# A change to a kernel

A Trainium2 kernel in raw Bass. Each change is traced through the code before it is run; then its result is given, and at the end why.

## The inputs

From the reference program:

~~~python
kernel_name = 'mk_flamingo_gated_d4_seqx_r8_6d53f1'
~~~

The reference program's inputs, by name, type and shape:

~~~text
x: float32 [16, 256, 128]
ctx_1024: float32 [16, 64, 128]
mask_Bx1xSxS2_ik1: int32 [16, 1, 256, 64]
g_xattn: float32 [4]
g_ffn: float32 [4]
L0_xattn_WQ: float32 [16, 128, 64]
L0_xattn_WK: float32 [16, 128, 64]
L0_xattn_WV: float32 [16, 128, 64]
L0_xattn_WO: float32 [1024, 128]
L0_ffn_weight: float32 [128, 128]
L0_ffn_bias: float32 [128]
L0_ffn_delta_w: float32 [128, 4]
L0_ffn_delta_act: float32 [1]
L1_xattn_Wv: float32 [8, 8]
L1_xattn_Wk: float32 [8, 8]
L1_xattn_Wq: float32 [8, 8]
L1_ffn_proj: float32 [128, 16]
L1_ffn_C1: float32 [16, 64]
L1_ffn_Win1: float32 [129, 64]
L1_ffn_Wout1: float32 [512, 64]
L1_ffn_C2: float32 [16, 64]
L1_ffn_Win2: float32 [513, 64]
L1_ffn_Wout2: float32 [128, 64]
L2_xattn_w_sim: float32 [384]
L2_xattn_b_sim: float32 [1]
L2_xattn_W_qv: float32 [512, 128]
L2_xattn_b_qv: float32 [128]
L2_ffn_input_ids: int32 [2, 64]
L2_ffn_gate_w: float32 [16, 128]
L2_ffn_gate_b: float32 [16]
L2_ffn_w13: float32 [16, 128, 128]
L2_ffn_w2: float32 [16, 128, 64]
L2_ffn_w13_s: float32 [128, 128]
L2_ffn_w2_s: float32 [128, 64]
L3_xattn_Wq: float32 [128, 128]
L3_xattn_bq: float32 [128]
L3_xattn_Wk: float32 [128, 128]
L3_xattn_bk: float32 [128]
L3_xattn_Wv: float32 [128, 128]
L3_xattn_bv: float32 [128]
L3_xattn_Wp: float32 [128, 128]
L3_xattn_bp: float32 [128]
L3_ffn_Wg: float32 [128, 8]
L3_ffn_W_in: float32 [8, 128, 512]
L3_ffn_W_out: float32 [8, 256, 128]
~~~

## The kernel

This version passes the check below. Parts that the changes do not touch are left out, as marked.

~~~python
import concourse.bass as bass
from concourse import mybir
from contextlib import ExitStack
class Steps:
    def __init__(self, eng, sem):
        self.eng, self.sem, self.n, self.base = eng, sem, 0, 0
    def __call__(self, ins):
        ins.then_inc(self.sem, 1)
        self.n += 1
        self.eng.wait_ge(self.sem, self.base + self.n)
    def loop(self, start, end, per, body):
        before = self.n
# ... lines 13 to 17 left out
def flamingo_stack(nc, A, out):
    f32, bf16, i32, u32 = mybir.dt.float32, mybir.dt.bfloat16, mybir.dt.int32, mybir.dt.uint32
    ALU, ACT, AX = mybir.AluOpType, mybir.ActivationFunctionType, mybir.AxisListType
    MUL, ADD, SUB, MAX, MIN = ALU.mult, ALU.add, ALU.subtract, ALU.max, ALU.min
    ds = bass.ds
    B, S, D, T = 16, 256, 128, 64
    NT = B * S // 128
# ... lines 25 to 38 left out
    with ctx:
# ... lines 40 to 48 left out
        mean, rstd = sb("mean", [128, NT]), sb("rstd", [128, NT])
        lnt = sb("lnt", [128, 4, NT])
# ... lines 51 to 56 left out
        xn = sb("xn", [128, 2, TPG, D])
# ... lines 58 to 100 left out
        g_built, stats_ready = sem("g_built"), sem("stats_ready")
        biased, masked = sem("biased"), sem("masked")
        layer_done = sem("layer_done")
        class Att:
            def __init__(self):
                self.xn, self.xT, self.xT_evac = sem("att_xn"), sem("att_xT"), sem("att_xT_evac")
# ... lines 107 to 111 left out
        class Narrow:
            def __init__(self):
                self.xn, self.xT, self.xT_evac = sem("n_xn"), sem("n_xT"), sem("n_xT_evac")
# ... lines 115 to 122 left out
        class Front:
            def __init__(self):
                self.xn, self.xT, self.xT_evac = sem("front_xn"), sem("front_xT"), sem("front_xT_evac")
# ... lines 126 to 142 left out
        m = type("L2Attention", (), {name: sem(f"m_{name}") for name in (
            "g2", "rb", "rb_evac", "u", "u_evac", "xn", "xT", "xT_evac", "s", "max", "sub", "exp", "normed", "pT", "pT_evac",
# ... lines 145 to 150 left out
        F2S = {"xn": 3, "xT": NG - FA, "xT_evac": NG - FA, "lg": NG - FA, "lg_evac": NG - FA}
# ... lines 152 to 155 left out
        T3, F3S = NG, {"xn": NG + 3, "xT": 2 * NG - FA, "xT_evac": 2 * NG - FA, "lg": 2 * NG - FA}
# ... lines 157 to 232 left out
        mx83, ix83 = scratch(big_b, 2560, 128, NT, 8), scratch(big_b, 2816, 128, NT, 8).bitcast(u32)
        onehot = big_b[:, 3072:3328].bitcast(bf16).rearrange("p (k e t) -> p k e t", k=TOP3, e=NE3)
        idx2, slots3 = scratch(big_b, 3328, 128, TOP3, NT), scratch(big_b, 3392, 128, TOP3, NT).bitcast(i32)
        rank = scratch(big_b, 3456, 128, TOP3 * NE3 * TPG + NE3)
        kept, place = scratch(big_b, 3528, 128, TOP3, NE3, TPG), scratch(big_b, 3592, 128, TOP3, NE3, TPG)
        room, origin = scratch(big_b, 3656, 128, TOP3, NE3), scratch(big_b, 3672, 128, TOP3, NE3)
        counts = big_b[:, 3688:3704].bitcast(bf16).rearrange("p (n c) -> p n c", n=2)
        packed = scratch(big_b, 3704, 128, TOP3, TPG)
        token, slot_no = scratch(big_b, 3712, 128, NT).bitcast(i32), scratch(big_b, 3744, 128, ST3).bitcast(i32)
        slot_f, numbers3 = scratch(big_b, 3754, 128, ST3), scratch(big_b, 3764, 128, NE3, ST3).bitcast(i32)
        second, gate3 = scratch(big_b, 3844, 128, NE3, ST3), scratch(big_b, 3924, 128, TOP3, NT)
        deviation, var3, tmp3 = (lnt[:, k] for k in range(3))
        spread3 = lnt[:, 1]
        PX = D + NE3
        TURNED_AT, PROJECTED_AT = [6] * (B - 2) + [5, 4], [6] * (B - 1) + [5]
        wp3T, gate_bias = scratch(att, 2600, 128, 2, D), wp3x[:, PX:PX + NE3]
        pr, small3 = scratch(att, 0, 128, NT, NE3 + TOP3), scratch(att, 384, 128, 8, TOP3, NT)
        limits = scratch(att, 896, 128, NE3, NT)
        slot_var, slot_root, slot_tmp, slot_shift = (scratch(att, 1920 + 80 * k, 128, NE3, ST3) for k in range(4))
        mask_int = big_a[:, 0:B * S].bitcast(i32)
        notmask = big_a[:, B * S:B * S * 3 // 2].bitcast(bf16).rearrange("p (b s) -> p b s", b=B)
# ... lines 254 to 259 stand in the diff
        keys_mid = (xnT[:, 1], xn[:, 1].rearrange("p j d -> p (j d)"))
        KEY_BANKS = tuple(range(8)) + (6, 0, 1, 2, 3, 7, 4, 5) + tuple((7, 4, 5)[n % 3] for n in range(H + 4))
        zs, dz, ztmp, s1, s2, et1, et2, scan0 = (scratch(big_a, 512 * k, 128, NT, E1) for k in range(8))
        small = scratch(big_a, 4096, 128, 8, NT)
        a4, aT = scratch(big_a, 4352, 128, TPG, 128), scratch(big_a, 4864, 48, GW)
        g1s, g2s, z1s, z2s = (scratch(big_a, 5376 + 512 * k, 128, GW) for k in range(4))
        estats = scratch(big_a, 7424, 128, NT, 6)
        hT = scratch(big_a, 8192, 128, 4, GW)
        block = ctx.enter_context(nc.Block())
        w0 = big_b[:, 0:4 * 16 * 128].rearrange("p (w h d) -> p w h d", w=4, h=H)
        wqT, wkT, wvT, wo = (w0[0:64, k] for k in range(4))
        wqkT = big_b[:, 4 * 2048:5 * 2048].rearrange("p (h d) -> p h d", h=H)
        g0 = big_a[:, :].rearrange("p (b n) -> p b n", b=B)
        g1, g3 = (store[:, 0:B * HT // 2].rearrange("p (b n) -> p b n", b=B) for store in (big_b, big_a))
        @block.sync
        def _(sp):
            for dst, src in ((wkT, "wkT0"), (wqT, "wqT0")):
                sp.dma_start(dst, A[src]).then_inc(dma_wqk, 16)
            for dst, src in ((wvT, "wvT0"), (wo, "wo0")):
                sp.dma_start(dst, A[src]).then_inc(dma_wvo, 16)
            sp.dma_start(ctxT[:, :], A["ctxT"]).then_inc(dma_ctx, 16)
            sp.dma_start(x[:, 0:TPG, :], A["x"][:, 0:TPG, :]).then_inc(dma_x_first, 16)
# ... lines 282 to 359 left out
        def _(pe):
# ... lines 361 to 408 left out
            def attention0(s, G):
                def to_features(b):
# ... lines 411 to 419 left out
                    mm.then_inc(s.xT, 1)
# ... lines 421 to 523 left out
            def narrow_attention(L, s, G, down2=None):
                wide, t0 = L == 3, 0 if L == 1 else B
                def feat(b):
                    return qT[:, b % 2] if wide else xnT[:, (b + 1) % 2, 0:S]
                def to_features(b):
                    pe.wait_ge(s.xn, t0 + b + 1)
                    if b and not wide:
                        pe.wait_ge(s.xT_evac, t0 + b)
# ... lines 532 to 542 left out
                    mm.then_inc(s.xT, 1)
                def queries(b):
                    pe.wait_ge(s.xT_evac, t0 + b + 1)
                    dst = bank[7][:, S:2 * S] if b < 2 else bank[6][:, 0:S]
                    nc.tensor.matmul(dst, wblk[:, 1], xnT[:, b % 2, 0:S], start=True, stop=True).then_inc(s.q, 1)
                def natural(b, j):
                    pe.wait_ge(s.q_evac if wide else s.xT_evac, b + 1)
                    if b or j:
                        pe.wait_ge(s.free, 2 * t0 + 2 * b + j)
                    if b and j == 0 and wide:
                        pe.wait_ge(s.nmT_evac, t0 + b)
                        pe.wait_ge(s.v_evac, t0 + b)
# ... lines 555 to 565 left out
                def turned(b):
                    if b:
                        pe.wait_ge(s.exp, 2 * t0 + 2 * b)
# ... lines 569 to 582 left out
                def maxima_transposes(b):
                    pe.wait_ge(s.split, t0 + b + 1)
# ... lines 585 to 594 left out
                def shift(b):
                    pe.wait_ge(s.nmT_evac, t0 + b + 1)
# ... lines 597 to 602 left out
                def values(b):
                    if wide:
                        pe.wait_ge(s.free, 2 * t0 + 2 * b + 2)
# ... lines 606 to 614 left out
                def weighted(b):
                    pe.wait_ge(s.v_evac, t0 + b + 1)
                    if b:
                        pe.wait_ge(s.y, t0 + b)
                    pe.wait_ge(s.exp, 2 * t0 + 2 * b + 2)
# ... lines 620 to 624 left out
                def output_tokens(b):
                    pe.wait_ge(s.o_evac, t0 + b + 1)
# ... lines 627 to 631 left out
                def output_features(b):
                    pe.wait_ge(s.y, t0 + b + 1)
# ... lines 634 to 762 left out
            def quantised_ffn():
# ... lines 764 to 768 left out
                def attention_features():
# ... lines 770 to 772 left out
                    mm.then_inc(narrow.xT, 1)
# ... lines 774 to 806 left out
            def mumoe(features_s, similarities):
# ... lines 808 to 812 left out
                def features(g):
# ... lines 814 to 825 left out
                    mm.then_inc(front_sems.xT, 1)
# ... lines 827 to 918 left out
            def similarity_steps():
                def features(g):
# ... lines 921 to 923 left out
                    mm.then_inc(m.xT, 1)
# ... lines 925 to 1038 left out
            def experts2(similarity_turns):
                def features(g):
                    pe.wait_ge(front_sems.xn, F2S["xn"] + g + 1)
# ... lines 1042 to 1047 left out
                    mm.then_inc(front_sems.xT, 1)
# ... lines 1049 to 1101 left out
            def experts3():
                chunks = CHUNKS3
                def features(q):
# ... lines 1105 to 1112 left out
                    mm.then_inc(m.xT, 1)
# ... lines 1114 to 1168 left out
        def _(act):
# ... lines 1170 to 1190 left out
            def exp2_deltas():
                act.wait_ge(dma_late, 8 * 16)
                nc.scalar.activation(deltas[:, :], deltas[:, :], ACT.Tanh, scale=4.0).then_inc(tables_done, 1)
                act.wait_ge(tables_done, 2)
                nc.scalar.activation(deltas[:, :], deltas[:, :], ACT.Exp, scale=0.5 * 0.6931471805599453).then_inc(tables_done, 1)
            def ffn_norms(g):
# ... lines 1197 to 1199 left out
                for j in range(TPG):
                    t = TPG * g + j
                    ins = nc.scalar.activation(unrounded[:, g % 2, j], x[:, t], ACT.Identity, bias=lnt[:, 2, t:t + 1],
                                               scale=rstd[:, t:t + 1])
# ... lines 1204 to 1207 left out
            def masks(k):
# ... lines 1209 to 1212 left out
                nc.scalar.activation(notmask.rearrange("p b s -> p (b s)")[:, part], big_a[:, part], ACT.Relu,
                                     scale=-1.0, bias=1.0).then_inc(masked, 1)
            def attention0(s):
                scale = 64 ** -0.5
                def norms(b):
                    act.wait_ge(s.ready, 1 if 2 * b < TPG else 2)
                    if b:
                        act.wait_ge(s.xT, b)
                    for j in range(2):
                        t = 2 * b + j
                        ins = nc.scalar.activation(xn[:, 0, j], x[:, t], ACT.Identity, bias=lnt[:, 2, t:t + 1],
                                                   scale=rstd[:, t:t + 1])
                    ins.then_inc(s.xn, 1)
                def feature_evac(b):
                    act.wait_ge(s.xT, b + 1)
# ... lines 1228 to 1234 left out
                def exponentials(b):
                    act.wait_ge(s.shifted, b + 1)
                    for j in range(2):
                        for h in range(2):
                            nc.scalar.activation(probs[:, j, h * 512:(h + 1) * 512], bank[2 * j + h][:, :],
                                                 ACT.Exp, scale=scale).then_inc(s.exp, 1)
# ... lines 1241 to 1246 left out
                norms(0)
# ... lines 1248 to 1252 left out
                norms(1)
# ... lines 1254 to 1268 left out
                for b in range(B):
# ... lines 1270 to 1275 left out
                    if b + 2 < B:
                        norms(b + 2)
                    if b == 1:
                        weights_evac()
                    if b > 2 and b % 2:
                        ffn_norms((b - 3) // 2)
                    if b > 7 and b % 2 == 0:
                        masks((b - 8) // 2)
                    if b > 4:
                        half_evac(*divmod(b - 5, 2))
                    turned_evac(b, 0)
                    turned_evac(b, 1)
                    if b + 2 < B:
                        feature_evac(b + 2)
                    turned_evac(b, 2)
                    if b + 1 < B:
                        maxima_evac(b + 1)
                    turned_evac(b, 3)
            def narrow_attention(L, s, scale):
                wide, t0 = L == 3, 0 if L == 1 else B
                def feature_evac(b):
                    act.wait_ge(s.xT, t0 + b + 1)
                    cp = nc.scalar.copy(xnT[:, (b if wide else b + 1) % 2, 0:S], bank[7 if wide and b < 2 else 6][:, 0:S])
                    if b >= B - AHEAD and not wide:
# ... lines 1300 to 1305 stand in the diff
                                         bias=colb[:, COL_BQ:COL_BQ + 1]).then_inc(s.q_evac, 1)
                def maxima_evac(b):
                    act.wait_ge(s.nmT, t0 + b + 1)
                    nmT = bank[4][:, 0:128] if wide else bank[6][:, S:S + 128]
                    cp = nc.scalar.copy(msplitT[:, :], nmT.bitcast(bf16))
                    if not wide and b + 1 >= B - AHEAD and b + 1 < B:
                        cp = nc.scalar.copy(lg[:, b + 1 - (B - AHEAD), 0:E1], bank[6][:, 3 * 128:3 * 128 + E1])
                    cp.then_inc(s.nmT_evac, 1)
                def exponentials(b):
                    act.wait_ge(s.shifted, t0 + b + 1)
                    for half in range(2):
                        nc.scalar.activation(pT[:, 2 * half:2 * half + 2].rearrange("p i c s -> p (i c s)"),
                                             psum[:, 1024 * half:1024 * (half + 1)], ACT.Exp, scale=scale).then_inc(s.exp, 1)
                def output_evac(b):
                    act.wait_ge(s.o, t0 + b + 1)
                    nc.scalar.copy(oF.rearrange("p c s -> p (c s)"), bank[7]).then_inc(s.o_evac, 1)
                def turned_evac(b):
                    act.wait_ge(s.yT, b + 1)
                    nc.scalar.copy(xnT[:, 1, S:2 * S], bank[TURNED_AT[b]][:, S:2 * S]).then_inc(s.yT_evac, 1)
                for b in range(2):
                    if b or wide:
                        feature_evac(b)
                    if b == 0:
                        nc.scalar.activation(warm[:, 1:2], ones[0:1, 0:1], ACT.Exp)
                    if wide:
                        query_evac(b)
                maxima_evac(0)
                if wide:
                    act.wait_ge(e.down, NC2 * NG)
                for b in range(B):
                    exponentials(b)
                    if b + 2 < B and not wide:
                        feature_evac(b + 2)
                    if wide and b == B - 1:
                        turned_evac(b - 1)
# ... lines 1341 to 1346 stand in the diff
                    if b + 1 < B:
                        maxima_evac(b + 1)
                if wide:
                    turned_evac(B - 1)
                    act.wait_ge(k3.softmax, 1)
                    nc.scalar.activation(pr, pr, ACT.Exp).then_inc(k3.softmax, 1)
            def similarity_row():
                for n in range(2):
                    act.wait_ge(m.rb, n + 1)
                    nc.scalar.activation(rb[:, n * 512:(n + 1) * 512], bank[3 + n][0:96, :], ACT.Identity,
                                         bias=colb[0:96, COL_BSIM:COL_BSIM + 1]).then_inc(m.rb_evac, 1)
            def similarity_values(n):
                act.wait_ge(m.u, n + 1)
                nc.scalar.copy(u2[:, 4 * n:4 * n + 4], bank[5 + n][:, :].rearrange("p (g d) -> p g d", g=4)) \
                    .then_inc(m.u_evac, 1)
            def quantised_ffn():
                half_evac(HALVED - 1, 1)
                similarity_row()
                similarity_values(0)
                similarity_values(1)
                ffn_norms(NG - 1)
                act.wait_ge(q_xT, turned_to(NG - 2))
                nc.scalar.copy(xnT[:, 0], bank[0][:, :]).then_inc(q_xT_evac, 1)
                act.wait_ge(narrow.xT, 1)
# ... lines 1371 to 1373 left out
            def mumoe(first_similar):
                def norms(g):
                    act.wait_ge(front_sems.xT, max(g - FA - 1, 1))
                    for j in range(TPG):
                        t = TPG * g + j
                        ins = nc.scalar.activation(xn[:, g % 2, j], x[:, t], ACT.Identity, bias=lnt[:, 2, t:t + 1],
                                                   scale=rstd[:, t:t + 1])
                    ins.then_inc(front_sems.xn, 1)
# ... lines 1382 to 1387 left out
                def feature_evac(g):
                    act.wait_ge(front_sems.xT, g - FA + 1)
# ... lines 1390 to 1422 left out
                norms(FA + 1)
                norms(FA + 2)
# ... lines 1425 to 1428 left out
                norms(FA + 3)
# ... lines 1430 to 1445 left out
            def layer3_keys(n):
                act.wait_ge(keys_mm, (5, 7)[n])
                nc.scalar.activation(khat[:, n * 512:(n + 1) * 512], bank[(5, 7)[n]][:, :], ACT.Identity,
                                     bias=colb[:, COL_BK:COL_BK + 1]).then_inc(keys_evac, 1)
# ... lines 1450 to 1453 left out
            def layer3_products():
                act.wait_ge(keys_mm, 8)
                act.wait_ge(tables_done, 1)
                nc.scalar.activation(wp3x[:, D:PX + NE3], bank[7][:, 0:2 * NE3], ACT.Copy, scale=tg[:, 3:4]).then_inc(keys_evac, 1)
            def similar_features(g):
                act.wait_ge(m.xT, g + 1)
                nc.scalar.copy(xnT[:, g % 2], bank[0][:, :]).then_inc(m.xT_evac, 1)
            def similarity_attention():
                nc.scalar.activation(warm[:, 3:4], ones[0:1, 0:1], ACT.Exp)
                for g in range(NG):
# ... lines 1464 to 1466 left out
                    nc.scalar.activation(ew, bank[6][0:2, 0:S], ACT.Exp, bias=mrow[:, 0:1],
# ... lines 1468 to 1479 left out
            def experts2():
                def features(g):
                    act.wait_ge(front_sems.xT, F2S["xT"] + g + 1)
# ... lines 1483 to 1510 left out
            def experts3():
                chunks = CHUNKS3
                def norms(q):
                    ex, i, n = chunks[q]
                    act.wait_ge(k3.root, LOAD_OF[q] + 1)
                    for j in range(i, i + n):
                        ins = nc.scalar.activation(xs[:, ex, j, 0:D], xs[:, ex, j, 0:D], ACT.Identity,
                                                   bias=slot_shift[:, ex, j:j + 1], scale=slot_root[:, ex, j:j + 1])
                    ins.then_inc(k3.normed, 1)
                def features(q):
                    w = chunks[q][2] * 128
                    act.wait_ge(m.xT, T3 + q + 1)
# ... lines 1523 to 1536 left out
                norms(1)
# ... lines 1538 to 1540 left out
                norms(2)
                for q in range(1, len(chunks)):
                    if q + 2 < len(chunks):
                        norms(q + 2)
# ... lines 1545 to 1548 left out
                for g in range(NG):
                    returned, earlier = dma_return[g]
                    act.wait_ge(returned, earlier + 16 * TOP3)
                    for k in (0, 1) if g in SCALED_GROUPS else (1,):
                        for t in range(TPG * g, TPG * g + TPG):
                            row = yt[:, k, t * D:(t + 1) * D]
                            ins = nc.scalar.activation(row, row, ACT.Copy, scale=gate3[:, k, t:t + 1])
                    ins.then_inc(k3.scaled, 1)
                for g in SCALED_LAST:
                    returned, earlier = dma_return[g]
                    act.wait_ge(returned, earlier + 16 * TOP3 + 16)
                    for t in range(TPG * g, TPG * g + TPG):
                        row = y_last[:, t * D:(t + 1) * D]
                        ins = nc.scalar.activation(row, row, ACT.Copy, scale=gate_last[:, 0, t:t + 1])
# ... lines 1563 to 1576 left out
        def _(pool):
# ... lines 1578 to 1581 left out
                                            khat[:, ds(b * T, T)].unsqueeze(1).broadcast_to([128, H // 2, T]),
                                            head8[:, :].unsqueeze(2).broadcast_to([128, H // 2, T]), MUL).then_inc(g_built, 1)
            def similarity_rows(part):
                rounded = lambda rows: nc.gpsimd.tensor_copy(rb3[rows], rb[rows])
                remainder = lambda rows: nc.gpsimd.tensor_tensor(rb[rows], rb[rows], rb3[rows], SUB)
                middle, low = slice(32, 64), slice(64, 96)
                if part == 0:
                    pool.wait_ge(m.rb_evac, 2)
                    step(rounded(slice(0, 96)))
                elif part == 1:
                    step(remainder(middle))
                    step(rounded(middle))
                elif part == 2:
                    step(remainder(low))
                    step(rounded(low))
                else:
                    step(remainder(low))
                    step(rounded(low))
                    pool.drain().then_inc(m.g2, 1)
            def attention_norms(n, s):
                t0 = (n - 1) * B
# ... lines 1603 to 1609 stand in the diff
                    if n == 1 and 2 * b == 2 * TPG:
                        pool.wait_ge(stats_ready, 1)
                    if n == 1 and b in (B - AHEAD, B - AHEAD + TPG):
                        first = b - (B - AHEAD)
                        pool.wait_ge(s.split, first // 2 + 5)
                        moments_and_roots(slice(first, first + TPG))
                    if n == 1 and b >= B - AHEAD:
# ... lines 1617 to 1628 stand in the diff
                    if n == 2:
                        pool.wait_ge(s.xn, t0 + b + 1)
                        tiles = x[:, 2 * b:2 * b + 2, :]
                        nc.gpsimd.tensor_tensor(tiles, tiles, pbias3[:, :].unsqueeze(1).broadcast_to([128, 2, D]),
                                                ADD).then_inc(biased, 1)
                        if b == 3:
                            row_numbers()
                        if b > 5:
                            to_slots(b - 6, 0)
                            to_slots(b - 6, 1)
            def similarity_keys():
                for k in range(3):
                    bias_k = colb[32 * k:32 * k + 32, COL_BSIM:COL_BSIM + 1]
                    step(nc.gpsimd.tensor_tensor(bias_k, bias_k, ident[32 * k:32 * k + 32, 32 * k:32 * k + 1], MUL))
                step(nc.gpsimd.memset(w2x, 0.0))
                nc.gpsimd.tensor_copy(w2x[:, :, 0:1], colb[:, COL_W2:COL_W2 + 1].unsqueeze(1).broadcast_to([128, 3, 1])) \
                    .then_inc(m.g2, 1)
                nc.gpsimd.tensor_scalar(g2, ctxT[:, :], colb[:, COL_W3:COL_W3 + 1], colb[:, COL_W1:COL_W1 + 1],
                                        MUL, ADD).then_inc(m.g2, 1)
            def moments_and_roots(tiles):
                me, ve, mo, vo = (stats[:, tiles, k] for k in (1, 2, 4, 5))
                apart, spread, square, v = (lnt[:, k, tiles] for k in range(4))
                mu, r, tt, ts = mean[:, tiles], rstd[:, tiles], nc.gpsimd.tensor_tensor, nc.gpsimd.tensor_scalar
                step(tt(apart, me, mo, SUB))
# ... lines 1653 to 1665 left out
            def statistics0(g):
                tiles = slice(TPG * g, TPG * g + TPG)
                shift = lnt[:, 2, tiles]
                pool.wait_ge(att_sems.normed, 4 * g + 5)
                moments_and_roots(tiles)
                step(nc.gpsimd.tensor_tensor(shift, mean[:, tiles], rstd[:, tiles], MUL))
                nc.gpsimd.tensor_scalar(shift, shift, -1.0, None, MUL).then_inc(att_sems.ready, 1)
            def norm_ahead(t, dst):
                return nc.gpsimd.tensor_scalar(dst, x[:, t], mean[:, t:t + 1], rstd[:, t:t + 1], SUB, MUL)
# ... lines 1675 to 1702 left out
            def quantised_ffn():
                rescaled(NG - 2)
                pool.wait_ge(att_sems.ready, readied(NG - 1))
                for j in range(2):
                    ins = nc.gpsimd.tensor_scalar(xn[:, 0, j], x[:, j], mean[:, j:j + 1], rstd[:, j:j + 1], SUB, MUL)
# ... lines 1708 to 1710 left out
            def mumoe():
# ... lines 1712 to 1714 left out
                def norms(g):
                    pool.wait_ge(front_sems.xT, g - FA - 1)
                    for j in range(TPG):
                        t = TPG * g + j
                        ins = nc.gpsimd.tensor_scalar(xn[:, g % 2, j], x[:, t], mean[:, t:t + 1], rstd[:, t:t + 1], SUB, MUL)
                    ins.then_inc(r_xn, 1)
                def squares(q):
# ... lines 1722 to 1724 left out
                    step(nc.gpsimd.tensor_tensor(over, lg[:, tiles], small[:, 4, tiles].unsqueeze(2).broadcast_to(
                        [128, NT // 4, E1]), SUB))
# ... lines 1727 to 1739 left out
                norms(NG - 2)
                norms(NG - 1)
# ... lines 1742 to 1746 left out
            def similarity_norms():
                pool.wait_ge(stats_ready, 4)
                pool.wait_ge(front_sems.xT, NG - FA)
                for g in range(NG):
                    if g > 1:
                        pool.wait_ge(m.hc, g - 1)
                    if TPG * g == FIRST_SIMILAR:
                        pool.wait_ge(stats_ready, 5)
                    for j in range(TPG):
                        t = TPG * g + j
                        ins = nc.gpsimd.tensor_scalar(xn[:, g % 2, j], x[:, t], mean[:, t:t + 1], rstd[:, t:t + 1], SUB, MUL)
                    ins.then_inc(m.xn, 1)
            def norms_and_keys():
                def norms(g):
                    if g > 1:
                        pool.wait_ge(front_sems.xT, F2S["xT"] + g - 1)
                    for j in range(TPG):
                        t = TPG * g + j
                        ins = nc.gpsimd.tensor_scalar(xn[:, g % 2, j], x[:, t], mean[:, t:t + 1], rstd[:, t:t + 1], SUB, MUL)
                    ins.then_inc(front_sems.xn, 1)
# ... lines 1767 to 1770 left out
                pool.wait_ge(stats_ready, 6)
                pool.wait_ge(m.hc, NG - 1)
                norms(0)
                pool.wait_ge(m.hc, NG)
                norms(1)
                pool.wait_ge(keys_evac, 2 * H + 7)
                pool.wait_ge(m.o_read, NG)
                for g in range(2, NG):
                    keys(2 * g - 4)
                    keys(2 * g - 3)
                    if TPG * g == FIRST_NORMED:
                        pool.wait_ge(stats_ready, 7)
                    norms(g)
# ... lines 1784 to 1823 left out
            middle, shift = slice(2 * TPG, 6 * TPG), lnt[:, 2, 2 * TPG:6 * TPG]
            moments_and_roots(middle)
            step(nc.gpsimd.tensor_tensor(shift, mean[:, middle], rstd[:, middle], MUL))
            step(nc.gpsimd.tensor_scalar(shift, shift, -1.0, None, MUL))
            pool.wait_ge(narrow.xT, B)
# ... lines 1829 to 1842 left out
        def _(dve):
            step = Steps(dve, dve_step)
            tensor_scalar, tensor_tensor, stt = (nc.vector.tensor_scalar, nc.vector.tensor_tensor,
# ... lines 1846 to 1861 left out
            def inverse_root(dst, v, root, r, t):
                step(nc.vector.reciprocal(r, root))
                step(tensor_tensor(t, r, r, MUL))
                step(stt(t, t, -0.5, v, MUL, MUL))
                step(stt(dst, t, 1.5, r, ADD, MUL))
            def ln_statistics(n):
                me, ve, mo, vo = (stats[:, :, k] for k in (1, 2, 4, 5))
                step(tensor_tensor(lnt[:, 0], me, mo, SUB))
                step(tensor_tensor(mean[:, :], me, mo, ADD))
                step(tensor_scalar(mean[:, :], mean[:, :], 0.5, None, MUL))
                step(tensor_tensor(lnt[:, 1], ve, vo, ADD))
                step(stt(lnt[:, 2], lnt[:, 0], 0.25, lnt[:, 0], MUL, MUL))
                step(stt(lnt[:, 3], lnt[:, 1], 1.0 / D, lnt[:, 2], MUL, ADD))
                tensor_scalar(lnt[:, 3], lnt[:, 3], LN_EPS, None, ADD).then_inc(ln_var, 1)
                dve.wait_ge(ln_root, n - 1)
                inverse_root(rstd[:, :], lnt[:, 3], rstd[:, :], lnt[:, 0], lnt[:, 1])
            def part(v, tiles):
                return v[:, tiles] if tiles else v[:, 0:NT].rearrange("p (g t) -> p g t", t=2 * TPG)[:, 0:NG // 2:NG // 2 - 1]
            def moments_of(tiles):
                me, ve, mo, vo = (part(stats[:, :, k], tiles) for k in (1, 2, 4, 5))
                step(tensor_tensor(part(lnt[:, 0], tiles), me, mo, SUB))
                step(tensor_tensor(part(mean, tiles), me, mo, ADD))
                step(tensor_scalar(part(mean, tiles), part(mean, tiles), 0.5, None, MUL))
                step(tensor_tensor(part(lnt[:, 1], tiles), ve, vo, ADD))
                step(stt(part(lnt[:, 2], tiles), part(lnt[:, 0], tiles), 0.25, part(lnt[:, 0], tiles), MUL, MUL))
            def first_root(tiles):
                v, r = part(lnt[:, 3], tiles), part(rstd, tiles)
                step(stt(v, part(lnt[:, 1], tiles), 1.0 / D, part(lnt[:, 2], tiles), MUL, ADD))
                step(tensor_scalar(v, v, LN_EPS, None, ADD))
                step(tensor_scalar(r.bitcast(i32), v.bitcast(i32), -0.5, float(0x5f3759df), MUL, ADD))
            def better_root(tiles):
                v, r, w = part(lnt[:, 3], tiles), part(rstd, tiles), part(lnt[:, 0], tiles)
                step(tensor_tensor(w, r, r, MUL))
                step(stt(w, w, -0.5, v, MUL, MUL))
                step(stt(r, w, 1.5, r, ADD, MUL))
            def norm(dst, t):
                return tensor_scalar(dst, x[:, t], mean[:, ds(t, 1)], rstd[:, ds(t, 1)], SUB, MUL)
            def residual(n, t, o, out_read, count, tiles=1, statistics=True):
                view = x[:, ds(t, tiles), :]
                gate = tg[:, n // 2 + 4 * (n % 2):n // 2 + 4 * (n % 2) + 1]
                stt(view, o.rearrange("p (j d) -> p j d", d=D), gate, view, MUL, ADD).then_inc(out_read, 1)
# ... lines 1903 to 1909 left out
            def block_scales(g):
                dve.wait_ge(q_normed, g + 1)
                amax, scale, inv = (qsc[:, g % 2, k, :] for k in range(3))
# ... lines 1913 to 1916 left out
                step(tensor_scalar(scale, amax, 0.25, deltas[:, 4:5], MUL, MUL))
                nc.vector.reciprocal(inv, scale).then_inc(q_rounded, 1)
            def rounded(g):
# ... lines 1920 to 1927 left out
                tensor_tensor(src, src, dst, SUB).then_inc(q_rounded, 1)
# ... lines 1929 to 1933 left out
            def quantise(dst, src, nblk, factor, at=0):
                blocks = src.rearrange("p (n k) -> p n k", k=32)
                amax, scale, inv = (qsc[:, at, k, 0:nblk] for k in range(3))
# ... lines 1937 to 1940 left out
                if factor is None:
                    step(stt(scale, amax, 0.25, deltas[:, 0:nblk], MUL, MUL))
                else:
                    step(tensor_scalar(scale, amax, 0.25, factor, MUL, MUL))
                step(nc.vector.reciprocal(inv, scale))
# ... lines 1946 to 1950 left out
                return tensor_tensor(src, src, dst, SUB)
# ... lines 1952 to 1966 left out
            def attention0(s):
# ... lines 1968 to 1973 left out
                def split(b):
# ... lines 1975 to 1977 left out
                    tensor_tensor(parts[:, :, 8:16], both, parts[:, :, 0:8], SUB).then_inc(s.nmax, 1)
# ... lines 1979 to 1985 left out
                def first_statistics(tiles):
# ... lines 1987 to 1992 left out
                    stt(lnt[:, 2, tiles], mean[:, tiles], -1.0, rstd[:, tiles], MUL, MUL).then_inc(s.ready, 1)
# ... lines 1994 to 2018 left out
            def narrow_attention(L, s, last_output):
                wide, t0 = L == 3, 0 if L == 1 else B
                n = 2 if L == 1 else 6
                heads = "p (k a e) -> p k a e"
                def maxima(b, j):
                    dve.wait_ge(s.nat, 2 * t0 + 2 * b + j + 1)
                    nc.vector.tensor_reduce(nmax[:, j], psum[:, 2048:3072].rearrange("p (h t) -> p h t", t=T),
                                            AX.X, MAX, negate=True).then_inc(s.free, 1)
                def split(b):
                    dve.wait_ge(s.free, 2 * t0 + 2 * b + 2)
# ... lines 2029 to 2031 left out
                    tensor_tensor(parts[:, :, 4:8], both, parts[:, :, 0:4], SUB).then_inc(s.split, 1)
                def values(b):
                    dve.wait_ge(s.v, t0 + b + 1)
                    for j in range(2 if wide else 0):
                        t = 2 * b + j
                        stt(lg[:, t, 0:NE3], bank[5][:, 128 + j * NE3:128 + (j + 1) * NE3], spread3[:, t:t + 1], gate_bias, MUL, ADD)
                    v = bank[5 if wide else 0][:, 0:128].rearrange("p (k a d) -> p a k d", k=8, a=2)
                    for a in range(2):
                        rows_a = slice(64 * a, 64 * a + 64)
                        dst = vz[rows_a, b % 2, :, 9 * a:9 * a + HD]
                        if wide:
                            bias = vbias3[rows_a, :].rearrange("p (k a d) -> p a k d", k=8, a=2)
                            ins = tensor_tensor(dst, v[rows_a, a], bias[:, a], ADD)
# ... lines 2045 to 2047 left out
                def output(b):
                    dve.wait_ge(s.oT, t0 + b + 1)
# ... lines 2050 to 2054 left out
                def added(b):
                    tiles = x[:, 2 * b:2 * b + 2, :]
                    dve.wait_ge(s.y, t0 + b + 1)
                    step(stt(tiles, y[:, :, :], tg[:, 1:2], tiles, MUL, ADD))
                    token_statistics(2 * b, 2)
                def projected(b):
                    dve.wait_ge(s.p, b + 1)
                    dve.wait_ge(biased, NG + b + 1)
                    dve.wait_ge(s.v_evac, t0 + b + 1)
                    tiles, both = slice(2 * b, 2 * b + 2), bank[PROJECTED_AT[b]][:, 0:2 * PX].rearrange("p (j c) -> p j c", j=2)
                    step(tensor_tensor(lg[:, tiles, 0:NE3], lg[:, tiles, 0:NE3], both[:, :, D:PX], ADD))
                    stt(x[:, tiles], both[:, :, 0:D], tg[:, 3:4], x[:, tiles], MUL, ADD).then_inc(s.p_read, 1)
# ... lines 2067 to 2100 left out
                def slots(i):
# ... lines 2102 to 2107 left out
                    tensor_tensor(at[:, 1], wide(origin[:, 1]), r[:, 1], SUB)
# ... lines 2109 to 2115 left out
                def layer1():
                    middle, rest = slice(2 * TPG, SETTLED), slice(SETTLED, NT)
# ... lines 2118 to 2122 left out
                    for b in range(B):
# ... lines 2124 to 2126 left out
                        if b == 1:
# ... lines 2128 to 2130 left out
                            nc.vector.drain().then_inc(stats_ready, 1)
                        if b == 2:
                            dve.wait_ge(layer_done, 2)
                            moments_of(rest)
                            first_root(rest)
                        if b > 1:
                            added(b - 2)
                        if b == 3:
                            better_root(rest)
                        if b == 4:
                            better_root(rest)
                            better_root(rest)
                            nc.vector.drain().then_inc(stats_ready, 1)
# ... lines 2144 to 2153 left out
                def layer3():
# ... lines 2155 to 2159 left out
                    rest = slice(SETTLED, NT)
                    for b in range(B - 1):
                        if b:
                            output(b - 1)
                        if b > 1:
                            projected(b - 2)
                        maxima(b + 1, 0)
                        if b == 1:
                            dve.wait_ge(layer_done, 7)
                            moments_of(rest)
                        if b == 2:
                            constants()
                        if b > 1:
                            choices(b - 2)
                            moments(b - 2)
                            mark(b - 2)
                        maxima(b + 1, 1)
                        split(b + 1)
                        if b == 0:
                            token_statistics(SETTLED, TPG)
                            nc.vector.drain().then_inc(layer_done, 1)
                        if b == 1:
                            first_root(rest)
                            better_root(rest)
                        if b == 2:
# ... lines 2185 to 2190 stand in the diff
                            dve.wait_ge(s.p, b)
                            take_ranks(b - 2, bank[6][:, 400:440])
                            slots(b - 2)
                    output(B - 2)
                    projected(B - 3)
                    choices(B - 3)
                    moments(B - 3)
                    mark(NB3 - 3)
                    output(B - 1)
                    projected(B - 2)
                    take_ranks(NB3 - 3, bank[3][:, 0:40])
                    slots(NB3 - 3)
                    choices(B - 2)
                    moments(B - 2)
                    mark(NB3 - 2)
                    projected(B - 1)
                    take_ranks(NB3 - 2, bank[2][:, 0:40])
                    slots(NB3 - 2)
                    choices(B - 1)
                    moments(B - 1)
                    mark(NB3 - 1)
                    take_ranks(NB3 - 1, bank[1][:, 0:40])
# ... lines 2213 to 2217 left out
            def quantised_ffn():
# ... lines 2219 to 2228 left out
                stt(lnt[:, 2, last], mean[:, last], -1.0, rstd[:, last], MUL, MUL).then_inc(att_sems.ready, 1)
# ... lines 2230 to 2239 left out
            class Entmax:
# ... lines 2241 to 2250 left out
                def variances(self):
# ... lines 2252 to 2259 left out
                    step(tensor_tensor(dm, me, mo, SUB))
                    step(tensor_tensor(vs, ve, vo, ADD))
                    step(tensor_tensor(dm, dm, dm, MUL))
                    step(stt(g, vs, 4.0 / E1, dm, MUL, ADD))
# ... lines 2264 to 2275 left out
                def deltas(self):
                    o, tt, flat = self, tensor_tensor, lambda v: v.rearrange("p t e -> p (t e)")
                    step(tt(o.d, o.zs, o.wide(o.zs[:, :, 0]), SUB))
# ... lines 2279 to 2283 left out
                    step(tt(o.s2, o.wide(o.small[0]), o.s2, SUB))
# ... lines 2285 to 2288 left out
                def thresholds(self):
                    o, sm, reduce, tt = self, self.small, nc.vector.tensor_reduce, tensor_tensor
                    dve.wait_ge(ent_sqrt, o.count)
                    step(tt(o.et1, o.s1, o.et2, SUB))
# ... lines 2293 to 2298 left out
            def mumoe():
                def rank1(g):
                    dve.wait_ge(r_z1, g + 1)
                    dve.wait_ge(r_g_evac, 2 * g + 1)
                    stt(z1s, bank[3][:, :], colb[:, COL_IN1:COL_IN1 + 1], g1s, ADD, MUL).then_inc(r_z1s, 1)
                def rank2(g):
                    dve.wait_ge(r_z2, g + 1)
                    dve.wait_ge(r_g_evac, 2 * g + 2)
                    stt(z2s, bank[6][:, :], colb[:, COL_IN2:COL_IN2 + 1], g2s, ADD, MUL).then_inc(r_z2s, 1)
# ... lines 2308 to 2341 left out
                for g in range(4, NG):
# ... lines 2343 to 2347 left out
                    if g == 6:
                        better_root(settled)
                        nc.vector.drain().then_inc(stats_ready, 1)
# ... lines 2351 to 2358 left out
            def similarity_attention(last_output):
                first, rest = slice(0, FIRST_NORMED), slice(FIRST_SIMILAR, NT)
                def similarities(g):
# ... lines 2362 to 2366 left out
                    tensor_tensor(p4, sim, peak.unsqueeze(2).broadcast_to([128, TPG, T]), SUB).then_inc(m.sub, 1)
# ... lines 2368 to 2382 left out
                def own_weights(g):
# ... lines 2384 to 2386 left out
                    for k in range(2):
                        ins = stt(wb[:, k], wqv[:, 3], hc[:, k:k + 1], wqv[:, 0], MUL, ADD)
# ... lines 2389 to 2394 left out
                def output(g):
# ... lines 2396 to 2398 left out
                    stt(tiles, o, tg[:, 2:3], tiles, MUL, ADD).then_inc(m.o_read, 1)
# ... lines 2400 to 2404 left out
                for g in range(NG):
# ... lines 2406 to 2414 left out
                    if g == 1:
                        moments_of(rest)
                    if g in (2, 3):
                        better_root(rest)
# ... lines 2419 to 2427 left out
                    if g == 1:
                        first_root(rest)
                    if g == 2:
                        better_root(rest)
                    if g == 3:
                        nc.vector.drain().then_inc(stats_ready, 1)
# ... lines 2434 to 2437 left out
                    if g == 6:
                        nc.vector.drain().then_inc(stats_ready, 1)
# ... lines 2440 to 2451 left out
            def experts2(last_output):
                rest = slice(FIRST_NORMED, NT)
                def route(g):
# ... lines 2455 to 2471 left out
                    stt(comb2.rearrange("p e t -> p t e"), on2, 2.5, wide4(small2[:, 1]), MUL, MUL).then_inc(e.routed, 1)
# ... lines 2473 to 2508 left out
                for n in range(LAG + 1, NC2 * NG):
# ... lines 2510 to 2514 left out
                    if g and c == (LAG + 1 if g < NG - 1 else LAG):
                        token_statistics(TPG * (g - 1), TPG)
                    if n == LAG + 1:
                        dve.wait_ge(layer_done, 5)
                        moments_of(rest)
                    if n == LAG + 2:
                        first_root(rest)
                    if n in (LAG + 3, LAG + 4, LAG + 5):
                        better_root(rest)
                    if n == LAG + 6:
                        nc.vector.drain().then_inc(stats_ready, 1)
                    if g and g + 1 < NG and c == 4:
                        route(g + 1)
                    if g == NG - 1 and c == LAG:
                        nc.vector.drain().then_inc(layer_done, 1)
                        dve.wait_ge(layer_done, 6)
                        moments_of(slice(0, SETTLED))
                    if g == NG - 1 and c == LAG + 1:
                        first_root(slice(0, SETTLED))
                        better_root(slice(0, SETTLED))
                    if g == NG - 1 and c == LAG + 2:
# ... lines 2536 to 2541 stand in the diff
                step(tensor_scalar(v, variance, LN_EPS, None, ADD))
                step(tensor_scalar(r.bitcast(i32), v.bitcast(i32), -0.5, float(0x5f3759df), MUL, ADD))
                for _ in range(3):
                    step(tensor_tensor(w, r, r, MUL))
                    step(stt(w, w, -0.5, v, MUL, MUL))
                    step(stt(r, w, 1.5, r, ADD, MUL))
            def gates3():
                newton_root(deviation, var3, tmp3, xw[:, :, VAR])
                by_tile = lambda v: v.rearrange("p t k -> p k t")
                first = mx83[:, :, 0:1]
                deviations = deviation.unsqueeze(2)
                step(tensor_tensor(lg[:, :, 0:NE3], lg[:, :, 0:NE3], deviations.broadcast_to([128, NT, NE3]), MUL))
                step(tensor_tensor(mx83[:, :, 0:TOP3], mx83[:, :, 0:TOP3], deviations.broadcast_to([128, NT, TOP3]), MUL))
                tensor_tensor(pr[:, :, 0:NE3], lg[:, :, 0:NE3], first.broadcast_to([128, NT, NE3]), SUB)
                tensor_tensor(pr[:, :, NE3:NE3 + TOP3], mx83[:, :, 0:TOP3], first.broadcast_to([128, NT, TOP3]),
                              SUB).then_inc(k3.softmax, 1)
                number = kconst[:, 2, 0:NE3]
                step(stt(small3[:, 7, 0, 0:NE3], number, float(CAP3), rank[:, TOTALS], MUL, ADD))
                step(tensor_tensor(limits, onehot[:, 1], small3[:, 7, 0, 0:NE3].unsqueeze(2).broadcast_to([128, NE3, NT]), MUL))
                nc.vector.tensor_reduce(small3[:, 0, 1], limits.rearrange("p e t -> p t e"), AX.X, ADD)
                nc.vector.memset(small3[:, 0, 0], 0.0)
                step(nc.vector.tensor_copy(small3[:, 1], slots3))
                step(tensor_tensor(small3[:, 0], small3[:, 1], small3[:, 0], ALU.is_ge))
                step(stt(small3[:, 0], small3[:, 1], float(NOWHERE // 2), small3[:, 0], ALU.is_lt, MUL))
# ... lines 2566 to 2574 left out
                step(stt(gate3, small3[:, 4], tg[:, 7:8], small3[:, 6, 0:1].broadcast_to([128, TOP3, NT]), MUL, MUL))
# ... lines 2576 to 2578 left out
            def experts3():
                chunks = CHUNKS3
                def roots(n):
# ... lines 2582 to 2584 left out
                    if n == 0:
# ... lines 2586 to 2588 left out
                        for j in range(TPG):
                            row = xs[:, 0, j, 0:D]
                            ins = tensor_scalar(row, row, xs[:, 0, j, MEAN:MEAN + 1], slot_root[:, 0, j:j + 1], SUB, MUL)
                            if j % 2:
                                ins.then_inc(k3.normed, 1)
                    else:
                        newton_root(of(slot_root), of(slot_var), of(slot_tmp), of(xs)[:, :, :, VAR])
                        stt(of(slot_shift), of(xs)[:, :, :, MEAN], -1.0, of(slot_root), MUL, MUL).then_inc(k3.root, 1)
                    stt(of(numbers3), of(second), float(B * S), of(xs)[:, :, :, ID], MUL, ADD).then_inc(k3.numbered, 1)
# ... lines 2598 to 2616 left out
                def added(g):
# ... lines 2618 to 2623 left out
                    else:
                        for t in range(TPG * g, TPG * g + TPG):
                            ins = stt(x[:, t], yt[:, 0, t * D:(t + 1) * D], gate3[:, 0, t:t + 1], x[:, t], MUL, ADD)
# ... lines 2627 to 2629 left out
                def last_added(g):
# ... lines 2631 to 2635 left out
                    else:
                        dve.wait_ge(returned, earlier + 16 * TOP3 + 16)
                        for t in range(TPG * g, TPG * g + TPG):
                            ins = stt(x[:, t], y_last[:, t * D:(t + 1) * D], gate_last[:, 0, t:t + 1], x[:, t], MUL, ADD)
# ... lines 2640 to 2661 left out
            nc.vector.drain().then_inc(stats_ready, 1)
# ... lines 2663 to 2725 left out
~~~

## The check

Each version is built for the chip and then run in the instruction-level simulator with its race detector on. The run must end, and the outputs must be finite and agree with the reference within bounds. A version can fail by a data race, a semaphore race, a deadlock, NaN or inf, wrong values, a read of memory that it has not written, or a refusal by the build. The simulator fills memory that was never written with NaN and refuses most reads of bytes that still belong to an earlier tile.

## Change 1, to the kernel above

~~~diff
--- before.py
+++ after.py
@@ -254,6 +254,7 @@
         pT = att[:, 0:2 * HT].rearrange("p (i c s) -> p i c s", i=4, c=2)
         qT = vals[:, 4:8, :].rearrange("p (n a) d -> p n (a d)", n=2)
         SETTLED, FIRST_NORMED, FIRST_SIMILAR = NT - TPG, 3 * TPG, 5 * TPG
+        SCALED_NORMS = 4
         oF = att[:, 2 * HT:2 * HT + 512].rearrange("p (c s) -> p c s", c=2)
         vz = vals[:, 0:4, :].rearrange("p a d -> p (a d)").rearrange("p (n k e) -> p n k e", n=2, k=8)
         unrounded = scratch(big_b, 8192, 128, 2, TPG, D)
@@ -1300,6 +1301,18 @@
                         t = b - (B - AHEAD)
                         cp = nc.scalar.copy(xnT_all[:, t * 128:(t + 1) * 128], bank[6][:, 3 * 128:4 * 128])
                     cp.then_inc(s.xT_evac, 1)
+                def norms(b):
+                    if b == SCALED_NORMS:
+                        act.wait_ge(stats_ready, 8)
+                        act.wait_ge(s.xn, t0 + b)
+                    if 2 * b == SETTLED:
+                        act.wait_ge(stats_ready, 9)
+                    act.wait_ge(s.xT, t0 + b - 1)
+                    for j in range(2):
+                        t = 2 * b + j
+                        ins = nc.scalar.activation(xn[:, b % 2, j], x[:, t], ACT.Identity, bias=lnt[:, 2, t:t + 1],
+                                                   scale=rstd[:, t:t + 1])
+                    ins.then_inc(s.xn, 1)
                 def query_evac(b):
                     act.wait_ge(s.q, b + 1)
                     nc.scalar.activation(qT[:, b % 2], bank[7][:, S:2 * S] if b < 2 else bank[6][:, 0:S], ACT.Identity,
@@ -1341,6 +1354,8 @@
                     output_evac(b)
                     if wide and b + 2 < B:
                         feature_evac(b + 2)
+                        if b + SCALED_NORMS < B:
+                            norms(b + SCALED_NORMS)
                         query_evac(b + 2)
                     if wide and b and b < B - 1:
                         turned_evac(b - 1)
@@ -1603,7 +1618,8 @@
                 if n == 2:
                     pool.wait_ge(stats_ready, 8)
                 for b in range(1 if n == 1 else 0, B):
-                    if b > 1:
+                    by_scalar = n == 2 and b >= SCALED_NORMS
+                    if b > 1 and not by_scalar:
                         pool.wait_ge(s.xT, t0 + b - 1)
                     elif n == 1:
                         pool.wait_ge(q_xT, turned_to(NG - 1))
@@ -1617,12 +1633,13 @@
                         if b - TPG >= B - AHEAD:
                             pool.wait_ge(s.xT, b - TPG + 1)
                         norm_ahead(b - (B - AHEAD), ahead[b % 4])
-                    if 2 * b == SETTLED:
-                        pool.wait_ge(stats_ready, (2, 9)[n - 1])
-                    for j in range(2):
-                        t = 2 * b + j
-                        ins = nc.gpsimd.tensor_scalar(xn[:, b % 2, j], x[:, t], mean[:, t:t + 1], rstd[:, t:t + 1], SUB, MUL)
-                    ins.then_inc(s.xn, 1)
+                    if 2 * b == SETTLED and n == 1:
+                        pool.wait_ge(stats_ready, 2)
+                    if not by_scalar:
+                        for j in range(2):
+                            t = 2 * b + j
+                            ins = nc.gpsimd.tensor_scalar(xn[:, b % 2, j], x[:, t], mean[:, t:t + 1], rstd[:, t:t + 1], SUB, MUL)
+                        ins.then_inc(s.xn, 1)
                     if n == 1 and 3 <= b < 7:
                         pool.wait_ge(s.xn, b + 1)
                         similarity_rows(b - 3)
@@ -2185,6 +2202,7 @@
                             better_root(rest)
                             better_root(rest)
                             step(tensor_tensor(spread3[:, rest], lnt[:, 3, rest], rstd[:, rest], MUL))
+                            step(stt(lnt[:, 2, rest], mean[:, rest], -1.0, rstd[:, rest], MUL, MUL))
                             nc.vector.drain().then_inc(stats_ready, 1)
                         values(b + 1)
                         if b > 1:
@@ -2536,6 +2554,7 @@
                         better_root(slice(0, SETTLED))
                         better_root(slice(0, SETTLED))
                         step(tensor_tensor(spread3[:, 0:SETTLED], lnt[:, 3, 0:SETTLED], rstd[:, 0:SETTLED], MUL))
+                        step(stt(lnt[:, 2, 0:SETTLED], mean[:, 0:SETTLED], -1.0, rstd[:, 0:SETTLED], MUL, MUL))
                         nc.vector.drain().then_inc(stats_ready, 1)
                 return output
             def newton_root(r, v, w, variance):
~~~

### Trace

**Step 1. Hunks in order.**
- Hunk 1 adds the constant `SCALED_NORMS = 4`.
- Hunk 2 adds scalar-engine `norms(b)` in `narrow_attention`. It reads `x`, `lnt[:, 2]` and `rstd`, writes `xn[:, b % 2, j]`, waits on `stats_ready`, `s.xn` and `s.xT`, and increments `s.xn`.
- Hunk 3 calls `norms(b + 4)` in the wide loop, between `feature_evac(b + 2)` and `query_evac(b + 2)`.
- Hunk 4 defines `by_scalar` on Pool (n == 2, b >= 4) and skips the `s.xT` wait for those trips.
- Hunk 5 limits Pool's late `stats_ready` wait to n == 1 and skips Pool's norm and its increment when `by_scalar`.
- Hunk 6 makes DVE layer 3 write `lnt[:, 2, rest]` before a drain.
- Hunk 7 makes `experts2` write `lnt[:, 2, 0:SETTLED]` before a drain.

**Step 2. Sizes and trip coverage.** NT = 16*256/128 = 32. `shift = lnt[:, 2, 2 * TPG:6 * TPG]` and the tile slices do not print TPG. `bank[0][:, :]` holding one group of 128-token tiles gives TPG = 4, so SETTLED = 28 and B = 16. Pool's n == 2 loop does b = 0, 1, 2, 3. The scalar call needs b + 2 < 16 and b + 4 < 16, so loop trips 0 to 11 run norms(4) to norms(15). All 16 pairs are produced once, and the total of `s.xn` stays 16 for this layer.

**Step 3. Can different increments meet one `s.xn` wait?** Two engines now raise it. t0 = 16 for the wide layer. Pool's four norms bring it to 17, 18, 19, 20. The first scalar norm has b == 4 and runs `act.wait_ge(s.xn, t0 + b)`, which is 20, before it can increment to 21. Later scalar norms follow on the same queue, and the Trainium skill's PSUM page gives ScalarE as strict FIFO. Pool makes no further increment. Each value from 17 to 32 therefore has one producer. PE's `s.xn >= t0 + b + 1` and Pool's same wait each name a definite norm.

**Step 4. Is an `xn` slot overwritten while PE reads it?** norms(4) writes slot 0, last used by pair 2. `act.wait_ge(s.xT, t0 + b - 1)` is 19, which is pair 2's transpose completion (17 for pair 0, 18, 19). norms(9) waits 24, which is pair 7's, slot 1. norms(15) waits 30, pair 13's. Pool's b = 2 and 3 keep waits 17 and 18. The write from Pool to slot 0 (pair 2) is also complete before norms(4), through 20 on `s.xn`. The slots are safe.

**Step 5. Are the bias bytes written before use?** For t = 8..27, `lnt[:, 2, 0:SETTLED]` is written in `experts2` by a `step`, which waits for its completion, and the drain then increments `stats_ready`. Pool's old wait at layer start shows that this is count 8. norms(4) waits 8. For t = 28..31, `2 * b == SETTLED` holds at b = 14, and the wait for 9 matches the drain after the layer 3 write at DVE b == 2. norms(15) is behind it in the queue. The count 9 is the value that Pool used for the same tiles.

**Step 6. Does DVE destroy those bytes later?** `moments_of(rest)` at b == 1 writes only `lnt[:, 2]` columns 28..31, and `first_root(rest)` reads them in the same trip. The new `stt` overwrites them at b == 2 after both uses. Nothing printed touches columns 0..27 during the loop: `better_root` uses `lnt[:, 0]`, and `values` reads `spread3`, which is `lnt[:, 1]`. In `experts2`, `moments_of(slice(0, SETTLED))` had already taken row 2 as scratch, so its earlier readers were already required to be finished. `tmp3` is an alias of `lnt[:, 2]`, written by `gates3`. The call site is left out. If it follows `projected(B - 1)`, it is ordered through `biased >= NG + 16`, Pool's wait for `s.xn` = 32, and hence norms(15). The bodies of `moments`, `mark`, `choices` and `slots` are partly left out, so no claim is made about unseen scratch there.

**Step 7. Are the `x` reads ordered with the bias add and the residual?** Pool still runs `pool.wait_ge(s.xn, t0 + b + 1)` before adding `pbias3`. For b = 4 that is 21, the completion of norms(4). For b = 14 it is 31. `ins.then_inc` sits on the second tile only, and FIFO completion covers the first. Pool lost its `stats_ready` 9 wait, but the scalar norm of b = 14 waits on 9 and then raises `s.xn`, so DVE's statistics reads of x tiles 28..31 still precede the add. `projected(b)` waits `biased`, so its x write follows too. The removed `s.xT` wait protected only the `xn` slot, which Pool no longer writes.

**Step 8. Can the new queue position deadlock?** At scalar trip 0, norms(4) needs `s.xn` = 20. Pool norms(3) needs `s.xT` = 18, that is, PE's transpose of pair 1, fed by Pool's own pair 1. The preceding `feature_evac(2)` already required `s.xT` = 19. Pool's add in trips 0 to 2 needs its own `s.xn` only, and `row_numbers` comes after norms(3). At trip b, norms(b + 4) needs `s.xT` = 16 + b + 3, the same count that `feature_evac(b + 2)` has just met.

Could PE stand at the transpose of pair b + 4 before giving the scalar queue what it needs? From pair 2 on, features and queries share `bank[6][:, 0:S]`. The transpose of pair b + 4 must follow the evacuation of query b + 3, which is in scalar trip b + 1, after norms(b + 4). The exact PE wait line is left out, but that reuse of the bank demands it. `stats_ready` 9 comes from DVE trip 2, and norms(14) is in scalar trip 10, long after. Pool trips from 6 on run `to_slots(b - 6, ...)` behind the add of b, needing scalar trip b - 4. DVE's `projected(b - 2)` in its trip b needs, through `biased`, scalar trip b - 6. Neither closes a cycle.

**Step 9. Pool with n == 1.** `by_scalar` is false, so `b > 1 and not by_scalar` is unchanged, as are the elif, the wait for 2 and the norm. For n == 2 with b >= 4 the elif tests n == 1 and does nothing. `ins` is not used outside the guarded block in the printed lines.

**Step 10. Operands and values.** The activation computes func(scale*in + bias) with [128, 1] pointer operands in SBUF. `bias` = -mean*rstd and `scale` = rstd give (x - mean)*rstd up to fp32 rounding. The `stt` computes (mean * -1.0) * rstd with matching widths: 4 columns for `rest`, 28 for the other. rstd is final: its last `better_root` is above both added lines and each is a waited step. Identity is a filler function in every table set, so the Exp table remains valid. No space is added. The layer 3 gate logits also depend on these norms, so a near tie in routing could turn on the last bits, but the same form of norm serves layer 0 and the first experts.

**Step 11. Weighing.** No printed line leaves a gap. The riskiest new access is the scalar read of `lnt[:, 2]`, shared with DVE scratch. It is closed by `act.wait_ge(stats_ready, 8)` and the wait for 9 on the front side, and by the chain `s.xn`, `biased` on the back side. The two-producer semaphore is closed by `act.wait_ge(s.xn, t0 + b)`. What remains is unseen scratch use of row 2, or a routing tie. The forecast is that this version passes.

Verdict before the run: it passes the check (chance of passing: 87 in 100).

### Result

The version passed the check. It also gave the right result on a Trainium2 chip.

## Why change 1 passed

A near version failed with a semaphore race:

~~~text
SemaphoreRace: Activation (I-6981) increments semaphore 138:n_xn from 20 to 21 and is not ordered after Pool (I-8446)'s wait for it >= 20, which can be met by Pool (I-8444) (incremented it to 20) and also by this update: on hardware the wait may pass after either.
~~~

From that version to this one:

~~~diff
--- before.py
+++ after.py
@@ -1305,4 +1305,5 @@
                     if b == SCALED_NORMS:
                         act.wait_ge(stats_ready, 8)
+                        act.wait_ge(s.xn, t0 + b)
                     if 2 * b == SETTLED:
                         act.wait_ge(stats_ready, 9)
~~~

The change gives the semaphore `s.xn` a second incrementing engine in the wide layer, which is where it could most easily have broken. Pool's norms for b = 0 to 3 raise it from 16 to 17, 18, 19 and 20. The scalar engine's `norms(4)` raises it to 21, and its later norms carry it to 32. After its own fourth norm, Pool executes `pool.wait_ge(s.xn, t0 + b + 1)`, which is a wait for 20.

In the passing version, `act.wait_ge(s.xn, t0 + b)` makes the scalar engine see 20 before its first increment. Every increment up to 20 is then Pool's, and every one after it is the scalar engine's, in queue order.

The near version lacks only that line. Its waits on `stats_ready` and `s.xT` do not order the increment after Pool's fourth norm. The message names the pair: Activation's update from 20 to 21, and Pool's wait for 20, which Pool's own I-8444 or that update could meet.

The message asks that the increment be ordered after Pool's wait if it could also meet that wait. The repair shows that ordering it after the wait's intended producer is enough, because it can then no longer be the update that meets the wait. In the kernel before the change, the printed lines show Pool alone raising `s.xn` here, so the question did not arise.

The trace in hindsight. Step 3 decided the case: with t0 = 16 it placed Pool's norms at 17 to 20 and closed the handover with the scalar wait for 20, the line that the near version lacks.

Step 8 rested on a left-out PE wait and argued from the reuse of `bank[6][:, 0:S]`; the run settles that no deadlock arises. Step 6 left open unseen scratch use of `lnt[:, 2]`, and the left-out call site of `gates3`; Step 10 left a routing tie open. The pass in the simulator and the right result on the chip settle these for the inputs tested. TPG = 4 in Step 2 was inferred, not printed. Step 7's claim about the removed `s.xT` wait does not depend on the unprinted bodies of `row_numbers` and `to_slots`: for b >= 4 Pool's later work in the trip follows its wait on `s.xn`, which the scalar `norms(b)` raises only after waiting for the same `s.xT` count.

To carry over. When part of a loop's increments moves to a second engine on the same semaphore, check that the new engine's first increment is ordered after the old engine's last one, for example by a wait for its count, or else after every wait that it could otherwise help to meet, including the old engine's own.
